# A change to a kernel

A Trainium2 kernel in raw Bass for eight cores. Each change is traced through the code before it is run; then its result is given, and at the end why.

## The inputs

From the reference program:

~~~python
kernel_name = 'mk_seq_postln_d1_jaxref_1024_d3841e'
def setup_inputs(seed: int = 0):
    np.random.seed(seed)
    _w = jnp.asarray
    def _L0_attn_setup():
        import jax, jax.numpy as jnp
        import numpy as np
        import math
        B, T, C = (2, 2048, 1024)
        H = 16
        D = C // H
        def alibi_slopes(n_heads):
            start = 2.0 ** (-2.0 ** (-(math.log2(n_heads) - 3)))
            return jnp.asarray([start * start ** i for i in range(n_heads)], dtype=jnp.float32)
        key = jax.random.key(seed)
        ks = jax.random.split(key, 6)
        x = jax.random.normal(ks[0], (B, T, C), dtype=jnp.float32)
        W_attn = jax.random.normal(ks[1], (C, 3 * C), dtype=jnp.float32) * 0.02
        b_attn = jnp.zeros((3 * C,), dtype=jnp.float32)
        W_proj = jax.random.normal(ks[2], (C, C), dtype=jnp.float32) * 0.02
        b_proj = jnp.zeros((C,), dtype=jnp.float32)
        temperature = jnp.ones((1,), dtype=jnp.float32) * 2.0
        return {'x': x, 'W_attn': W_attn, 'b_attn': b_attn, 'W_proj': W_proj, 'b_proj': b_proj, 'temperature': temperature}
    _L0_attn_in = _L0_attn_setup()
    def _L0_ffn_setup():
        import jax, jax.numpy as jnp
        import numpy as np
        D_IN, D_HID = (1024, 4096)
        def _ternary(key, shape):
            return jax.random.randint(key, shape, -1, 2).astype(jnp.float32)
        def _tlin(x, w, s):
            return jnp.einsum('bsi,oi->bso', x, w) * s
        key = jax.random.key(seed)
        ks = jax.random.split(key, 12)
        inv = lambda fan: 1.0 / np.sqrt(fan).astype(np.float32)
        return {'x': jax.random.normal(ks[0], (4, 2048, D_IN), dtype=jnp.float32), 'w1_w': _ternary(ks[1], (D_HID, D_IN)), 'w1_s': jax.random.uniform(ks[2], (D_HID,), dtype=jnp.float32) * inv(D_IN), 'w2_w': _ternary(ks[3], (D_HID, D_IN)), 'w2_s': jax.random.uniform(ks[4], (D_HID,), dtype=jnp.float32) * inv(D_IN), 'h1_w': _ternary(ks[5], (D_HID, D_HID)), 'h1_s': jax.random.uniform(ks[6], (D_HID,), dtype=jnp.float32) * inv(D_HID), 'h2_w': _ternary(ks[7], (D_HID, D_HID)), 'h2_s': jax.random.uniform(ks[8], (D_HID,), dtype=jnp.float32) * inv(D_HID), 'w3_w': _ternary(ks[9], (D_IN, D_HID)), 'w3_s': jax.random.uniform(ks[10], (D_IN,), dtype=jnp.float32) * inv(D_HID)}
    _L0_ffn_in = _L0_ffn_setup()
    _d = {
        "L0_attn_x": _L0_attn_in["x"],
        "L0_attn_W_attn": _L0_attn_in["W_attn"],
        "L0_attn_b_attn": _L0_attn_in["b_attn"],
        "L0_attn_W_proj": _L0_attn_in["W_proj"],
        "L0_attn_b_proj": _L0_attn_in["b_proj"],
        "L0_attn_temperature": _L0_attn_in["temperature"],
        "L0_ffn_w1_w": _L0_ffn_in["w1_w"],
        "L0_ffn_w1_s": _L0_ffn_in["w1_s"],
        "L0_ffn_w2_w": _L0_ffn_in["w2_w"],
        "L0_ffn_w2_s": _L0_ffn_in["w2_s"],
        "L0_ffn_h1_w": _L0_ffn_in["h1_w"],
        "L0_ffn_h1_s": _L0_ffn_in["h1_s"],
        "L0_ffn_h2_w": _L0_ffn_in["h2_w"],
        "L0_ffn_h2_s": _L0_ffn_in["h2_s"],
        "L0_ffn_w3_w": _L0_ffn_in["w3_w"],
        "L0_ffn_w3_s": _L0_ffn_in["w3_s"],
    }
    _x0 = _d["L0_attn_x"]
    _d["L0_attn_x"] = jax.random.normal(jax.random.fold_in(jax.random.key(seed), 1), (4, 4096, 1024), dtype=_x0.dtype)
    del _x0
    return _d
~~~

## The kernel

This version passes the check below. Parts that the changes do not touch are left out, as marked.

~~~python
import math
import contextlib
import numpy as np
import ml_dtypes
import concourse.bass as bass
import concourse.mybir as mybir
from concourse.bass_utils import run_bass_kernel_spmd
F32 = mybir.dt.float32
BF16 = mybir.dt.bfloat16
AX = mybir.AxisListType
ALU = mybir.AluOpType
ACT = mybir.ActivationFunctionType
bf16 = ml_dtypes.bfloat16
B, T, C, H, D, HID = 4, 4096, 1024, 16, 64, 4096
NT = 2048
SUBS = ([0, 3, 4, 7, 8, 11, 12, 15], [1, 2, 5, 6, 9, 10, 13, 14])
NEG = -1.0e30
KTJ = [j // 2 + 1 for j in range(16)]
NSLOT = 5
P1 = [(j, ch, list(range(2 * ch, min(2 * ch + 2, KTJ[j]))))
      for j in range(16) for ch in range((KTJ[j] + 1) // 2)]
P2 = [(J, 2 * ktp) for J in range(4) for ktp in range(4 * J + 4)]
P2_END = [4, 12, 24, 40]
N1, N2 = len(P1), len(P2)
ROUNDS = []
for _n, (_J, _kt) in enumerate(P2):
# ... lines 27 to 29 left out
NR = len(ROUNDS)
class Local:
    def __init__(self, sem):
        self.sem, self.n = sem, 0
    def inc(self, ins):
        self.n += 1
        ins.then_inc(self.sem, 1)
        return self.n
def _build():
    nc = bass.Bass("TRN2", target_bir_lowering=False)
    def inp(name, shape, dtype=F32):
        return nc.dram_tensor(name, list(shape), dtype, kind="ExternalInput")
    def scratch(name, shape, dtype):
        return nc.dram_tensor(name, list(shape), dtype, kind="Internal")
# ... lines 44 to 51 left out
    w1T = inp("w1T", [C, HID])
    w2T = inp("w2T", [C, HID])
    h1T = inp("h1T", [HID, HID])
    h2T = inp("h2T", [HID, HID])
    w3T = inp("w3T", [HID, C])
    w3s = inp("w3s", [C])
# ... lines 58 to 64 left out
    out_h = nc.dram_tensor("out", [NT, C], F32, kind="ExternalOutput")
# ... lines 66 to 68 left out
    x2_scr = scratch("x2_scr", [NT, C], F32)
    x2fm_scr = scratch("x2fm_scr", [8, 128, NT], BF16)
# ... lines 71 to 74 left out
    def sbP(name, shape, dtype):
        return ctx.enter_context(nc.sbuf_tensor(name, list(shape), dtype))
    def sb(name, shape, dtype):
        return stage.enter_context(nc.sbuf_tensor(name, list(shape), dtype))
# ... lines 79 to 86 left out
    psum = ctx.enter_context(nc.psum_tensor("ps", [128, 4096], F32))
    psum_bf = psum.bitcast(BF16)
    def bank(i, p0=0, p1=128, off=0, n=512):
        return psum[p0:p1, 512 * i + off:512 * i + off + n]
    x_fm = sb("x_fm", [128, 8, T], BF16)
# ... lines 92 to 111 left out
    PT = [sb(f"PT{i}", [128, 1024], BF16) for i in range(2)]
# ... lines 113 to 133 left out
    a_buf = sb("a_buf", [128, 32, 1024], BF16)
    b_buf = sb("b_buf", [128, 32, 1024], BF16)
    x2fm_p = sb("x2fm_p", [128, 8, 1024], BF16)
    w1c = [sb(f"w1c{i}", [128, 8, 128], BF16) for i in range(2)]
    w2c = [sb(f"w2c{i}", [128, 8, 128], BF16) for i in range(2)]
    hc = [sb(f"hc{i}", [128, 16, 128], BF16) for i in range(2)]
    w3c = [sb(f"w3c{i}", [128, C], BF16) for i in range(2)]
    w3s_bc = sb("w3s_bc", [128, C], F32)
    silu_t = sb("silu_t", [128, 1024], F32)
    x2r = [sb(f"x2r{i}", [128, C], F32) for i in range(2)]
    zbuf2 = sb("zbuf2", [128, 4, C], F32)
    lnst2 = sb("lnst2", [128, 24], F32)
    outb = sb("outb", [128, C], F32)
    zsq2 = silu_t
    stage.close()
    es = contextlib.ExitStack()
    def sem(name):
        return es.enter_context(nc.semaphore(name))
# ... lines 152 to 164 left out
    s_p2, s_exp, s_pv, s_yev = sem("p2"), sem("exp"), sem("pv"), sem("yev")
# ... lines 166 to 172 left out
    s_var, s_sqrt = sem("var"), sem("sqrt")
# ... lines 174 to 176 left out
    s_w3s, s_x2l = sem("w3s"), sem("x2l")
    s_w12 = [sem("w120"), sem("w121")]
    s_hc = [sem("hc0"), sem("hc1")]
    s_w3c = [sem("w3c0"), sem("w3c1")]
    s_g1, s_g2, s_silu, s_glu = sem("g1"), sem("g2"), sem("silu"), sem("glu")
    s_hmm, s_gelu = sem("hmm"), sem("gelu")
    s_w3m, s_w3e, s_dloc = sem("w3m"), sem("w3e"), sem("dloc")
    s_x2r = [sem("x2r0"), sem("x2r1")]
    s_var2, s_sqrt2, s_ob, s_out = sem("var2"), sem("sqrt2"), sem("ob"), sem("out")
    def barrier(e, k):
        e.drain().then_inc(s_bar, 1)
        e.wait_ge(s_bar, 5 * k)
    def barrier_sync(e, k):
        e.nop().then_inc(s_bar, 1)
        e.wait_ge(s_bar, 5 * k)
    def a_gpsimd(e):
        for c in range(8):
            e.dma_start(out=x_fm[:, c, :], in_=xT_b[128 * c:128 * c + 128, :]).then_inc(s_ldx[c], 16)
            e.dma_start(out=Wa_sb[:, c, :], in_=W_attn[128 * c:128 * c + 128, :]).then_inc(s_ldx[c], 16)
        for c in range(8):
            e.dma_start(out=xo_fm[:, c, :], in_=xT_own[128 * c:128 * c + 128, :]).then_inc(s_xo, 16)
    def a_sync(e):
        e.dma_start(out=scales[:], in_=scales_in[:]).then_inc(s_small, 16)
        e.dma_start(out=tstat[0:1, 0:1], in_=temp[None, :]).then_inc(s_small, 16)
        e.dma_start(out=bq_f[:], in_=bqk_in[:, 0, :]).then_inc(s_small, 16)
        e.dma_start(out=bk_sb[:], in_=bqk_in[:, 1, :]).then_inc(s_small, 16)
# ... lines 203 to 206 left out
        e.dma_start(out=sbc[:], in_=vec_scr[16:17, 0:128].rearrange("a (p b) -> (a p) b", p=128)).then_inc(s_sbc, 16)
        e.dma_start(out=bv_bc[:], in_=b_attn[None, 2 * C:3 * C].broadcast_to([128, C])).then_inc(s_bv, 16)
        for oc in range(8):
            e.wait_ge(s_aev, 8 * oc + 8)
# ... lines 211 to 219 left out
    def a_tensor(e):
        g = 0
        for kind, n_j, W_off, x_src in (("K", 8, C, x_fm), ("Q", 4, 0, xo_fm)):
            for oc in range(8):
                for j in range(n_j):
# ... lines 225 to 228 left out
                    for c in range(8):
                        if g == 0:
                            e.wait_ge(s_ldx[c], 32)
                        mm = e.matmul(bank(g % 2), Wa_sb[:, c, W_off + 128 * oc:W_off + 128 * oc + 128],
                                      x_src[:, c, 512 * j:512 * j + 512], start=(c == 0), stop=(c == 7))
                    mm.then_inc(s_amm, 1)
                    g += 1
        for jt in range(32):
# ... lines 237 to 287 left out
    def slot_loads(h):
        return 96 * (h // NSLOT) + 80
    def slot_ready(h):
        return 96 * (h // NSLOT) + 96
# ... lines 292 to 298 left out
        def load_head(h):
            i = h % NSLOT
            if h >= NSLOT:
                e.wait_ge(s_pv, N2 * (h - NSLOT + 1))
            e.dma_start(out=Kh[i][0:64, :], in_=K_scr[h]).then_inc(s_slot[i], 16)
            e.dma_start(out=Kh[i][64:68, :], in_=biasrows[h]).then_inc(s_slot[i], 16)
            e.dma_start(out=Qh[i][0:64, :], in_=Q_scr[h]).then_inc(s_slot[i], 16)
            e.dma_start(out=Qh[i][64:68, :], in_=qinit[:]).then_inc(s_slot[i], 16)
            e.dma_start(out=Vh[i][:], in_=V_scr.rearrange("(kt p) (hh d) -> p kt hh d", p=128, d=65)[:, :, h, :]).then_inc(s_slot[i], 16)
# ... lines 308 to 340 left out
        def p1_max(h, J):
            if J == 0:
                e.wait_ge(s_mbf, h + 1)
            if 4 * h + J >= 1:
                e.wait_ge(s_mrow, 4 * h + J)
            for jj in range(4):
                mm = e.transpose(psum_bf[0:1, 7 * 1024 + 128 * jj:7 * 1024 + 128 * (jj + 1)],
                                 Mcols_bf[:, 4 * J + jj:4 * J + jj + 1], id_bf[:])
            mm.then_inc(s_mtr, 1)
        def pv(h, n):
            J, kt0 = P2[n]
            e.wait_ge(s_exp, N2 * h + n + 1)
            if kt0 == 0 and 4 * h + J >= 1:
                e.wait_ge(s_yev, 2 * (4 * h + J))
            for u in range(2):
                mm = e.matmul(bank(6, p1=65), Vh[h % NSLOT][:, kt0 + u, :], PT[n % 2][:, 512 * u:512 * u + 512],
                              start=(kt0 + u == 0), stop=(kt0 + u == 8 * J + 7))
            mm.then_inc(s_pv, 1)
# ... lines 359 to 412 left out
    def b_scalar(e):
        for h in range(H + 1):
            for r, (what, n) in enumerate(ROUNDS):
                if h < H and r >= N1:
                    J = r - N1
# ... lines 418 to 428 left out
    def ln_finalize(e, ln, loc, s_v, s_s, k):
        e.wait_ge(loc.sem, loc.n)
        loc.inc(e.tensor_scalar_mul(ln[:, 0:8], ln[:, 0:8], 1.0 / C))
        e.wait_ge(loc.sem, loc.n)
        loc.inc(e.tensor_tensor(ln[:, 8:12], ln[:, 0:4], ln[:, 0:4], ALU.mult))
        e.wait_ge(loc.sem, loc.n)
        loc.inc(e.tensor_tensor(ln[:, 4:8], ln[:, 4:8], ln[:, 8:12], ALU.subtract))
        e.wait_ge(loc.sem, loc.n)
        loc.inc(e.tensor_scalar_add(ln[:, 4:8], ln[:, 4:8], 1e-5))
        e.wait_ge(loc.sem, loc.n)
        e.reciprocal(ln[:, 8:12], ln[:, 4:8]).then_inc(s_v, 1)
        e.wait_ge(s_s, k + 1)
        loc.inc(e.tensor_tensor(ln[:, 16:20], ln[:, 12:16], ln[:, 12:16], ALU.mult))
        e.wait_ge(loc.sem, loc.n)
        loc.inc(e.tensor_tensor(ln[:, 16:20], ln[:, 16:20], ln[:, 4:8], ALU.mult))
        e.wait_ge(loc.sem, loc.n)
        loc.inc(e.tensor_scalar(ln[:, 16:20], ln[:, 16:20], -0.5, 1.5, ALU.mult, ALU.add))
        e.wait_ge(loc.sem, loc.n)
        loc.inc(e.tensor_tensor(ln[:, 20:24], ln[:, 12:16], ln[:, 16:20], ALU.mult))
        e.wait_ge(loc.sem, loc.n)
# ... lines 449 to 464 left out
    def c_sync(e):
        e.wait_ge(s_rec, 1)
        e.dma_start(out=vec_scr[0:16, :], in_=recips[:]).then_inc(s_recw, 16)
        for k in range(16):
            e.wait_ge(s_x2, k + 1)
            e.dma_start(out=x2_scr[128 * k:128 * k + 128, :], in_=x2t[k % 2][:]).then_inc(s_x2w[k % 2], 16)
            e.wait_ge(s_fm, k + 1)
            e.dma_start(out=x2fm_scr[:, :, 128 * k:128 * k + 128].rearrange("c p m -> p c m"), in_=fm_stage[:]).then_inc(s_fmw, 16)
    def c_tensor(e):
        def tail(k):
            e.wait_ge(s_x2b, k + 1)
            if k >= 1:
                e.wait_ge(s_fm, k)
            for c in range(8):
                mm = e.transpose(psum_bf[0:128, 6 * 1024 + 128 * c:6 * 1024 + 128 * (c + 1)],
                                 x2bf[k % 2][:, 128 * c:128 * c + 128], id_bf[:])
            mm.then_inc(s_tr, 1)
# ... lines 482 to 498 left out
        def tail(k):
            e.wait_ge(s_x2, k + 1)
            if k >= 2:
                e.wait_ge(s_tr, k - 1)
            e.copy(x2bf[k % 2][:], x2t[k % 2][:]).then_inc(s_x2b, 1)
            e.wait_ge(s_tr, k + 1)
            if k >= 1:
                e.wait_ge(s_fmw, 16 * k)
            e.copy(fm_stage[:], psum_bf[0:128, 6 * 1024:6 * 1024 + 1024]).then_inc(s_fm, 1)
        for tg in range(4):
# ... lines 509 to 515 left out
    def c_vector(e):
        loc = Local(s_cloc)
        def tail(k):
            q = k % 4
            if k >= 2:
                e.wait_ge(s_x2w[k % 2], 16 * (k // 2))
                e.wait_ge(s_x2b, k - 1)
            e.tensor_scalar(x2t[k % 2][:], zbuf[:, q, :], lnsnap[:, q:q + 1], lnsnap[:, 4 + q:5 + q],
                            ALU.subtract, ALU.mult).then_inc(s_x2, 1)
        e.wait_ge(s_sums, 256)
        e.reciprocal(recips[:], sums_all[:]).then_inc(s_rec, 1)
        for tt in range(16):
            tg, q = tt // 4, tt % 4
# ... lines 529 to 532 left out
            if tt >= 3:
                e.wait_ge(s_cmm, 2 * (tt - 2))
            e.tensor_tensor(y_n[tt % 3][:], ytile[tt % 3][:], rtile[tt % 3][:], ALU.mult).then_inc(s_yn, 1)
            e.wait_ge(s_xot[tt % 2], 16 * (tt // 2 + 1))
            if tt == 0:
                e.wait_ge(s_wp, 32)
            else:
                e.wait_ge(s_cev, 2 * tt)
            e.tensor_tensor(xb_t[:], xo_t[tt % 2][:], bproj_bc[:], ALU.add).then_inc(s_xb, 1)
            e.wait_ge(s_xb, tt + 1)
            if tg >= 1:
                e.wait_ge(s_x2, tt - 3)
            for nh in range(2):
                e.wait_ge(s_cmm, 2 * tt + nh + 1)
                e.tensor_tensor(zbuf[:, q, 512 * nh:512 * nh + 512], bank(2 * (tt % 3) + nh),
                                xb_t[:, 512 * nh:512 * nh + 512], ALU.add).then_inc(s_cev, 1)
            e.wait_ge(s_cev, 2 * tt + 2)
            loc.inc(e.reduce_sum(lnst[:, q:q + 1], zbuf[:, q, :], axis=AX.X))
# ... lines 551 to 553 left out
            if q == 3:
                ln_finalize(e, lnst, loc, s_var, s_sqrt, tg)
                if tg >= 1:
                    e.wait_ge(s_x2, 4 * tg)
                loc.inc(e.tensor_copy(lnsnap[:, 0:4], lnst[:, 0:4]))
                loc.inc(e.tensor_copy(lnsnap[:, 4:8], lnst[:, 20:24]))
# ... lines 560 to 562 left out
    def d_gpsimd(e):
        for p in range(2):
            for o in range(32):
                n = 32 * p + o
                if n >= 2:
                    e.wait_ge(s_g2, 2 * (n - 1))
                e.dma_start(out=w1c[o % 2][:], in_=w1T[:, 128 * o:128 * o + 128].rearrange("(c q) m -> q c m", q=128)).then_inc(s_w12[o % 2], 16)
                e.dma_start(out=w2c[o % 2][:], in_=w2T[:, 128 * o:128 * o + 128].rearrange("(c q) m -> q c m", q=128)).then_inc(s_w12[o % 2], 16)
            for li, hT in enumerate((h1T, h2T)):
                for k in range(64):
                    o, half = k // 2, k % 2
                    n = 128 * p + 64 * li + k
                    if n >= 2:
                        e.wait_ge(s_hmm, n - 1)
                    e.dma_start(out=hc[k % 2][:], in_=hT[2048 * half:2048 * half + 2048, 128 * o:128 * o + 128]
                                .rearrange("(c q) m -> q c m", q=128)).then_inc(s_hc[k % 2], 16)
            for tg in range(2):
                for c in range(32):
                    n = 64 * p + 32 * tg + c
                    if n >= 2:
                        e.wait_ge(s_w3m, n - 1)
                    e.dma_start(out=w3c[c % 2][:], in_=w3T[128 * c:128 * c + 128, :]).then_inc(s_w3c[c % 2], 16)
    def d_sync(e):
        for i in range(2):
            e.wait_ge(s_x2w[i], 128)
        e.wait_ge(s_fmw, 256)
        e.dma_start(out=w3s_bc[:], in_=w3s[None, :].broadcast_to([128, C])).then_inc(s_w3s, 16)
        for p in range(2):
            if p == 1:
                e.wait_ge(s_g2, 64)
            e.dma_start(out=x2fm_p[:], in_=x2fm_scr[:, :, 1024 * p:1024 * p + 1024].rearrange("c p2 m -> p2 c m")).then_inc(s_x2l, 16)
            for tg in range(2):
                G = 2 * p + tg
                for q in range(4):
                    n = 4 * G + q
                    if n >= 2:
                        e.wait_ge(s_w3e, 2 * (n - 1))
                    e.dma_start(out=x2r[q % 2][:], in_=x2_scr[128 * n:128 * n + 128, :]).then_inc(s_x2r[q % 2], 16)
                for q in range(4):
                    n = 4 * G + q
                    e.wait_ge(s_ob, n + 1)
                    e.dma_start(out=out_h[128 * n:128 * n + 128, :], in_=outb[:]).then_inc(s_out, 16)
        e.wait_ge(s_out, 256)
    def d_tensor(e):
        for p in range(2):
            for o in range(32):
                e.wait_ge(s_w12[o % 2], 32 * (16 * p + o // 2 + 1))
                if o == 0:
                    e.wait_ge(s_x2l, 16 * (p + 1))
                for ts in range(2):
                    n = 64 * p + 2 * o + ts
                    if o >= 1:
                        e.wait_ge(s_silu, n - 1)
                    elif p == 1:
                        e.wait_ge(s_w3e, 16)
                    for c in range(8):
                        mm = e.matmul(bank(ts), w1c[o % 2][:, c, :], x2fm_p[:, c, 512 * ts:512 * ts + 512],
                                      start=(c == 0), stop=(c == 7))
                    mm.then_inc(s_g1, 1)
                    if o >= 1:
                        e.wait_ge(s_glu, n - 1)
                    for c in range(8):
                        mm = e.matmul(bank(2 + ts), w2c[o % 2][:, c, :], x2fm_p[:, c, 512 * ts:512 * ts + 512],
                                      start=(c == 0), stop=(c == 7))
                    mm.then_inc(s_g2, 1)
            for li, src in enumerate((a_buf, b_buf)):
                for k in range(64):
                    o, half = k // 2, k % 2
                    e.wait_ge(s_hc[k % 2], 16 * (64 * p + 32 * li + k // 2 + 1))
                    for ts in range(2):
                        if half == 0:
                            n = 128 * p + 64 * li + 2 * o + ts
                            if n >= 2:
                                e.wait_ge(s_gelu, n - 1)
                            if li == 0 and o == 0 and p == 1:
                                e.wait_ge(s_w3e, 16)
                        for c in range(16):
                            kk = 16 * half + c
                            if ts == 0 and o == 0:
                                if li == 0:
                                    e.wait_ge(s_glu, 64 * p + 2 * kk + 2)
                                else:
                                    e.wait_ge(s_gelu, 128 * p + 2 * kk + 2)
                            mm = e.matmul(bank(4 + ts), hc[k % 2][:, c, :], src[:, kk, 512 * ts:512 * ts + 512],
                                          start=(kk == 0), stop=(kk == 31))
                    mm.then_inc(s_hmm, 1)
            for tg in range(2):
                G = 2 * p + tg
                for c in range(32):
                    e.wait_ge(s_w3c[c % 2], 16 * (16 * G + c // 2 + 1))
                    if tg == 0:
                        e.wait_ge(s_gelu, 128 * p + 64 + 2 * c + 2)
                    for q in range(4):
                        for nh in range(2):
                            if c == 0:
                                if tg == 1:
                                    e.wait_ge(s_w3e, 8 * (G - 1) + 2 * q + nh + 1)
                                elif q < 2:
                                    e.wait_ge(s_silu, 64 * (p + 1))
                                    e.wait_ge(s_glu, 64 * (p + 1))
                                elif q == 2:
                                    e.wait_ge(s_gelu, 128 * (p + 1))
                                elif p == 1:
                                    e.wait_ge(s_w3e, 16)
                            mm = e.matmul(bank(2 * q + nh), a_buf[:, c, 512 * tg + 128 * q:512 * tg + 128 * q + 128],
                                          w3c[c % 2][:, 512 * nh:512 * nh + 512], start=(c == 0), stop=(c == 31))
                    mm.then_inc(s_w3m, 1)
    def d_scalar(e):
        for p in range(2):
            for o in range(32):
                for ts in range(2):
                    n = 64 * p + 2 * o + ts
                    e.wait_ge(s_g1, n + 1)
                    if n >= 2:
                        e.wait_ge(s_glu, n - 1)
                    if p == 1 and o == 0 and ts == 0:
                        e.wait_ge(s_ob, 8)
                    e.activation(silu_t[:, 512 * ts:512 * ts + 512], bank(ts), ACT.Silu, scale=scales[:, 0, o:o + 1]).then_inc(s_silu, 1)
            for li, dst in enumerate((b_buf, a_buf)):
                for o in range(32):
                    e.wait_ge(s_hmm, 128 * p + 64 * li + 2 * o + 2)
                    for ts in range(2):
                        e.activation(dst[:, o, 512 * ts:512 * ts + 512], bank(4 + ts), ACT.Gelu,
                                     scale=scales[:, 2 + li, o:o + 1]).then_inc(s_gelu, 1)
            for tg in range(2):
                e.wait_ge(s_var2, 2 * p + tg + 1)
                e.activation(lnst2[:, 12:16], lnst2[:, 8:12], ACT.Sqrt).then_inc(s_sqrt2, 1)
    def d_vector(e):
        loc = Local(s_dloc)
        loc.inc(e.memset(lnst2[:], 0.5))
        e.wait_ge(s_w3s, 16)
        for p in range(2):
            for o in range(32):
                for ts in range(2):
                    n = 64 * p + 2 * o + ts
                    e.wait_ge(s_g2, n + 1)
                    e.wait_ge(s_silu, n + 1)
                    if p == 1 and o == 0 and ts == 0:
                        e.wait_ge(s_w3m, 64)
                    e.scalar_tensor_tensor(a_buf[:, o, 512 * ts:512 * ts + 512], bank(2 + ts), scales[:, 1, o:o + 1],
                                           silu_t[:, 512 * ts:512 * ts + 512], ALU.mult, ALU.mult).then_inc(s_glu, 1)
            for tg in range(2):
                G = 2 * p + tg
                e.wait_ge(s_w3m, 32 * (G + 1))
                for q in range(4):
                    n = 4 * G + q
                    e.wait_ge(s_x2r[q % 2], 16 * (n // 2 + 1))
                    if G >= 1:
                        e.wait_ge(s_ob, n - 3)
                    for nh in range(2):
                        loc.inc(e.scalar_tensor_tensor(zbuf2[:, q, 512 * nh:512 * nh + 512], bank(2 * q + nh), 1.0,
                                                       w3s_bc[:, 512 * nh:512 * nh + 512], ALU.mult, ALU.mult))
                        e.wait_ge(loc.sem, loc.n)
                        e.tensor_tensor(zbuf2[:, q, 512 * nh:512 * nh + 512], zbuf2[:, q, 512 * nh:512 * nh + 512],
                                        x2r[q % 2][:, 512 * nh:512 * nh + 512], ALU.add).then_inc(s_w3e, 1)
                    e.wait_ge(s_w3e, 2 * n + 2)
                    loc.inc(e.reduce_sum(lnst2[:, q:q + 1], zbuf2[:, q, :], axis=AX.X))
                    e.wait_ge(loc.sem, loc.n)
                    loc.inc(e.tensor_tensor_reduce(out=zsq2[:], in0=zbuf2[:, q, :], in1=zbuf2[:, q, :], scale=1.0, scalar=0.0,
                                                   op0=ALU.mult, op1=ALU.add, accum_out=lnst2[:, 4 + q:5 + q]))
                ln_finalize(e, lnst2, loc, s_var2, s_sqrt2, G)
                for q in range(4):
                    n = 4 * G + q
                    if n >= 1:
                        e.wait_ge(s_out, 16 * n)
                    e.tensor_scalar(outb[:], zbuf2[:, q, :], lnst2[:, q:q + 1], lnst2[:, 20 + q:21 + q],
                                    ALU.subtract, ALU.mult).then_inc(s_ob, 1)
    with nc.Block() as block:
        @block.tensor
        def _(e):
            a_tensor(e)
            barrier(e, 1)
            b_tensor(e)
            barrier(e, 2)
            c_tensor(e)
            barrier(e, 3)
            d_tensor(e)
        @block.vector
        def _(e):
            a_vector(e)
            barrier(e, 1)
            b_vector(e)
            barrier(e, 2)
            c_vector(e)
            barrier(e, 3)
            d_vector(e)
        @block.scalar
        def _(e):
            a_scalar(e)
            barrier(e, 1)
            b_scalar(e)
            barrier(e, 2)
            c_scalar(e)
            barrier(e, 3)
            d_scalar(e)
        @block.gpsimd
        def _(e):
            a_gpsimd(e)
            barrier(e, 1)
            barrier(e, 2)
            c_gpsimd(e)
            barrier(e, 3)
            d_gpsimd(e)
        @block.sync
        def _(e):
            a_sync(e)
            barrier_sync(e, 1)
            b_sync(e)
            barrier_sync(e, 2)
            c_sync(e)
            barrier_sync(e, 3)
            d_sync(e)
# ... lines 775 to 779 left out
_SLOPES = [_slope0 * _slope0 ** i for i in range(H)]
# ... lines 781 to 787 left out
        kk = kbase + np.arange(512)[None, :]
# ... lines 789 to 814 left out
_NC = None
def kernel(L0_attn_x, L0_attn_W_attn, L0_attn_b_attn, L0_attn_W_proj,
# ... lines 817 to 820 left out
    if _NC is None:
        _NC = _build()
# ... lines 823 to 850 left out
        b, half = c // 2, c % 2
# ... lines 852 to 861 left out
    res = run_bass_kernel_spmd(nc, in_maps, core_ids=list(range(8)))
    out = np.empty((B, T, C), dtype=np.float32)
    for c in range(8):
        b, half = c // 2, c % 2
# ... lines 866 to 871 left out
~~~

## The check

Each version is built for the chip and then run in the instruction-level simulator with its race detector on. The run must end, and the outputs must be finite and agree with the reference within bounds. A version can fail by a data race, a semaphore race, a deadlock, NaN or inf, wrong values, a read of memory that it has not written, or a refusal by the build. The simulator fills memory that was never written with NaN and refuses most reads of bytes that still belong to an earlier tile.

## Change 1, to the kernel above

~~~diff
--- before.py
+++ after.py
@@ -28,6 +28,17 @@
     if _n + 1 == P2_END[_J]:
         ROUNDS.append(("end", _J))
 NR = len(ROUNDS)
+NW = 6
+WSLOTS = []
+for _p in range(2):
+    WSLOTS += [("w12", _p, o) for o in range(32)]
+    WSLOTS += [("h", _p, k) for k in range(128)]
+    WSLOTS += [("w3", _p, k) for k in range(16)]
+WIDX = {w: n for n, w in enumerate(WSLOTS)}
+WVAL, _tot = [], [0] * NW
+for _n, _w in enumerate(WSLOTS):
+    _tot[_n % NW] += 32 if _w[0] == "w12" else 16
+    WVAL.append(_tot[_n % NW])
 class Local:
     def __init__(self, sem):
         self.sem, self.n = sem, 0
@@ -133,19 +144,19 @@
     stage = contextlib.ExitStack()
     a_buf = sb("a_buf", [128, 32, 1024], BF16)
     b_buf = sb("b_buf", [128, 32, 1024], BF16)
-    x2fm_p = sb("x2fm_p", [128, 8, 1024], BF16)
-    w1c = [sb(f"w1c{i}", [128, 8, 128], BF16) for i in range(2)]
-    w2c = [sb(f"w2c{i}", [128, 8, 128], BF16) for i in range(2)]
-    hc = [sb(f"hc{i}", [128, 16, 128], BF16) for i in range(2)]
-    w3c = [sb(f"w3c{i}", [128, C], BF16) for i in range(2)]
+    b_f32 = b_buf.bitcast(F32)
+    x2fm = sb("x2fm", [128, 8, NT], BF16)
+    wring = [sb(f"wring{i}", [128, 2048], BF16) for i in range(NW)]
     w3s_bc = sb("w3s_bc", [128, C], F32)
     silu_t = sb("silu_t", [128, 1024], F32)
-    x2r = [sb(f"x2r{i}", [128, C], F32) for i in range(2)]
-    zbuf2 = sb("zbuf2", [128, 4, C], F32)
-    lnst2 = sb("lnst2", [128, 24], F32)
-    outb = sb("outb", [128, C], F32)
-    zsq2 = silu_t
+    lnst2 = sb("lnst2", [128, 48], F32)
+    junk = sb("junk", [128, 1024], BF16)
+    outb = [sb(f"outb{i}", [128, C], F32) for i in range(2)]
     stage.close()
+    def zrow(q, half=None):
+        return b_f32[:, 2 * q:2 * q + 2, :] if half is None else b_f32[:, 2 * q + half, :]
+    def resid(q, half=None):
+        return b_f32[:, 16 + 2 * q:18 + 2 * q, :] if half is None else b_f32[:, 16 + 2 * q + half, :]
     es = contextlib.ExitStack()
     def sem(name):
         return es.enter_context(nc.semaphore(name))
@@ -175,14 +186,13 @@
     s_x2w = [sem("x2w0"), sem("x2w1")]
     s_fmw = sem("fmw")
     s_w3s, s_x2l = sem("w3s"), sem("x2l")
-    s_w12 = [sem("w120"), sem("w121")]
-    s_hc = [sem("hc0"), sem("hc1")]
-    s_w3c = [sem("w3c0"), sem("w3c1")]
+    s_w = [sem(f"w{i}") for i in range(NW)]
     s_g1, s_g2, s_silu, s_glu = sem("g1"), sem("g2"), sem("silu"), sem("glu")
-    s_hmm, s_gelu = sem("hmm"), sem("gelu")
-    s_w3m, s_w3e, s_dloc = sem("w3m"), sem("w3e"), sem("dloc")
-    s_x2r = [sem("x2r0"), sem("x2r1")]
-    s_var2, s_sqrt2, s_ob, s_out = sem("var2"), sem("sqrt2"), sem("ob"), sem("out")
+    s_h0, s_h1, s_gelu = sem("h0"), sem("h1"), sem("gelu")
+    s_w3m, s_w3q, s_w3e, s_dloc = sem("w3m"), sem("w3q"), sem("w3e"), sem("dloc")
+    s_res, s_zadd, s_sq = sem("res"), sem("zadd"), sem("sq")
+    s_var2, s_sqrt2, s_fin, s_ob = sem("var2"), sem("sqrt2"), sem("fin"), sem("ob")
+    s_out = [sem("out0"), sem("out1")]
     def barrier(e, k):
         e.drain().then_inc(s_bar, 1)
         e.wait_ge(s_bar, 5 * k)
@@ -560,173 +570,243 @@
                 e.wait_ge(loc.sem, loc.n)
         for k in range(12, 16):
             tail(k)
+    def slot_used(n):
+        kind, p, k = WSLOTS[n]
+        if kind == "w12":
+            return s_g2, 64 * p + 2 * k + 2
+        if kind == "h":
+            return s_h1, 128 * p + k + 1
+        if k % 8 == 7:
+            return s_w3q, 8 * (2 * p + k // 8) + 8
+        return s_w3m, 7 * (2 * p + k // 8) + k % 8 + 1
     def d_gpsimd(e):
-        for p in range(2):
-            for o in range(32):
-                n = 32 * p + o
-                if n >= 2:
-                    e.wait_ge(s_g2, 2 * (n - 1))
-                e.dma_start(out=w1c[o % 2][:], in_=w1T[:, 128 * o:128 * o + 128].rearrange("(c q) m -> q c m", q=128)).then_inc(s_w12[o % 2], 16)
-                e.dma_start(out=w2c[o % 2][:], in_=w2T[:, 128 * o:128 * o + 128].rearrange("(c q) m -> q c m", q=128)).then_inc(s_w12[o % 2], 16)
-            for li, hT in enumerate((h1T, h2T)):
-                for k in range(64):
-                    o, half = k // 2, k % 2
-                    n = 128 * p + 64 * li + k
-                    if n >= 2:
-                        e.wait_ge(s_hmm, n - 1)
-                    e.dma_start(out=hc[k % 2][:], in_=hT[2048 * half:2048 * half + 2048, 128 * o:128 * o + 128]
-                                .rearrange("(c q) m -> q c m", q=128)).then_inc(s_hc[k % 2], 16)
-            for tg in range(2):
-                for c in range(32):
-                    n = 64 * p + 32 * tg + c
-                    if n >= 2:
-                        e.wait_ge(s_w3m, n - 1)
-                    e.dma_start(out=w3c[c % 2][:], in_=w3T[128 * c:128 * c + 128, :]).then_inc(s_w3c[c % 2], 16)
+        for n, (kind, p, k) in enumerate(WSLOTS):
+            w = wring[n % NW]
+            if n >= NW:
+                e.wait_ge(*slot_used(n - NW))
+            if kind == "w12":
+                for i, wT in enumerate((w1T, w2T)):
+                    e.dma_start(out=w[:, 1024 * i:1024 * i + 1024].rearrange("q (c m) -> q c m", m=128),
+                                in_=wT[:, 128 * k:128 * k + 128].rearrange("(c q) m -> q c m", q=128)).then_inc(s_w[n % NW], 16)
+            elif kind == "h":
+                hT, o, half = (h1T, h2T)[k // 64], (k % 64) // 2, k % 2
+                e.dma_start(out=w.rearrange("q (c m) -> q c m", m=128),
+                            in_=hT[2048 * half:2048 * half + 2048, 128 * o:128 * o + 128]
+                            .rearrange("(c q) m -> q c m", q=128)).then_inc(s_w[n % NW], 16)
+            else:
+                nh, c4 = k // 8, k % 8
+                e.dma_start(out=w.rearrange("q (c m) -> q c m", m=512),
+                            in_=w3T[512 * c4:512 * c4 + 512, 512 * nh:512 * nh + 512]
+                            .rearrange("(c q) m -> q c m", q=128)).then_inc(s_w[n % NW], 16)
     def d_sync(e):
         for i in range(2):
             e.wait_ge(s_x2w[i], 128)
         e.wait_ge(s_fmw, 256)
+        for p in range(2):
+            e.dma_start(out=x2fm[:, :, 1024 * p:1024 * p + 1024],
+                        in_=x2fm_scr[:, :, 1024 * p:1024 * p + 1024].rearrange("c p2 m -> p2 c m")).then_inc(s_x2l, 16)
         e.dma_start(out=w3s_bc[:], in_=w3s[None, :].broadcast_to([128, C])).then_inc(s_w3s, 16)
         for p in range(2):
-            if p == 1:
-                e.wait_ge(s_g2, 64)
-            e.dma_start(out=x2fm_p[:], in_=x2fm_scr[:, :, 1024 * p:1024 * p + 1024].rearrange("c p2 m -> p2 c m")).then_inc(s_x2l, 16)
-            for tg in range(2):
-                G = 2 * p + tg
-                for q in range(4):
-                    n = 4 * G + q
-                    if n >= 2:
-                        e.wait_ge(s_w3e, 2 * (n - 1))
-                    e.dma_start(out=x2r[q % 2][:], in_=x2_scr[128 * n:128 * n + 128, :]).then_inc(s_x2r[q % 2], 16)
-                for q in range(4):
-                    n = 4 * G + q
-                    e.wait_ge(s_ob, n + 1)
-                    e.dma_start(out=out_h[128 * n:128 * n + 128, :], in_=outb[:]).then_inc(s_out, 16)
-        e.wait_ge(s_out, 256)
+            e.wait_ge(s_h1, 128 * p + 128)
+            for q in range(8):
+                n = 8 * p + q
+                e.dma_start(out=resid(q), in_=x2_scr[128 * n:128 * n + 128, :].rearrange("p (a b) -> p a b", a=2)).then_inc(s_res, 16)
+            for q in range(8):
+                n = 8 * p + q
+                e.wait_ge(s_ob, n + 1)
+                e.dma_start(out=out_h[128 * n:128 * n + 128, :], in_=outb[q % 2][:]).then_inc(s_out[q % 2], 16)
+        for i in range(2):
+            e.wait_ge(s_out[i], 128)
     def d_tensor(e):
         for p in range(2):
+            e.wait_ge(s_x2l, 16 * (p + 1))
             for o in range(32):
-                e.wait_ge(s_w12[o % 2], 32 * (16 * p + o // 2 + 1))
-                if o == 0:
-                    e.wait_ge(s_x2l, 16 * (p + 1))
+                sl = WIDX[("w12", p, o)]
+                e.wait_ge(s_w[sl % NW], WVAL[sl])
+                w = wring[sl % NW]
                 for ts in range(2):
                     n = 64 * p + 2 * o + ts
                     if o >= 1:
                         e.wait_ge(s_silu, n - 1)
                     elif p == 1:
-                        e.wait_ge(s_w3e, 16)
+                        e.wait_ge(s_w3e, 8 + ts + 1)
                     for c in range(8):
-                        mm = e.matmul(bank(ts), w1c[o % 2][:, c, :], x2fm_p[:, c, 512 * ts:512 * ts + 512],
+                        mm = e.matmul(bank(ts), w[:, 128 * c:128 * c + 128],
+                                      x2fm[:, c, 1024 * p + 512 * ts:1024 * p + 512 * ts + 512],
                                       start=(c == 0), stop=(c == 7))
                     mm.then_inc(s_g1, 1)
                     if o >= 1:
                         e.wait_ge(s_glu, n - 1)
+                    elif p == 1:
+                        e.wait_ge(s_w3e, 8 + 2 + ts + 1)
                     for c in range(8):
-                        mm = e.matmul(bank(2 + ts), w2c[o % 2][:, c, :], x2fm_p[:, c, 512 * ts:512 * ts + 512],
+                        mm = e.matmul(bank(2 + ts), w[:, 1024 + 128 * c:1024 + 128 * c + 128],
+                                      x2fm[:, c, 1024 * p + 512 * ts:1024 * p + 512 * ts + 512],
                                       start=(c == 0), stop=(c == 7))
                     mm.then_inc(s_g2, 1)
-            for li, src in enumerate((a_buf, b_buf)):
-                for k in range(64):
-                    o, half = k // 2, k % 2
-                    e.wait_ge(s_hc[k % 2], 16 * (64 * p + 32 * li + k // 2 + 1))
-                    for ts in range(2):
-                        if half == 0:
-                            n = 128 * p + 64 * li + 2 * o + ts
-                            if n >= 2:
-                                e.wait_ge(s_gelu, n - 1)
-                            if li == 0 and o == 0 and p == 1:
-                                e.wait_ge(s_w3e, 16)
-                        for c in range(16):
-                            kk = 16 * half + c
-                            if ts == 0 and o == 0:
-                                if li == 0:
-                                    e.wait_ge(s_glu, 64 * p + 2 * kk + 2)
-                                else:
-                                    e.wait_ge(s_gelu, 128 * p + 2 * kk + 2)
-                            mm = e.matmul(bank(4 + ts), hc[k % 2][:, c, :], src[:, kk, 512 * ts:512 * ts + 512],
-                                          start=(kk == 0), stop=(kk == 31))
-                    mm.then_inc(s_hmm, 1)
-            for tg in range(2):
-                G = 2 * p + tg
-                for c in range(32):
-                    e.wait_ge(s_w3c[c % 2], 16 * (16 * G + c // 2 + 1))
-                    if tg == 0:
+            for k in range(128):
+                li, o, half = k // 64, (k % 64) // 2, k % 2
+                src = (a_buf, b_buf)[li]
+                sl = WIDX[("h", p, k)]
+                e.wait_ge(s_w[sl % NW], WVAL[sl])
+                w = wring[sl % NW]
+                for ts in range(2):
+                    bk = 4 + 2 * (o % 2) + ts
+                    if half == 0:
+                        n = 128 * p + 64 * li + 2 * o + ts
+                        if n >= 4:
+                            e.wait_ge(s_gelu, n - 3)
+                        if li == 0 and o < 2 and p == 1:
+                            e.wait_ge(s_w3e, 16)
+                    for c in range(16):
+                        kk = 16 * half + c
+                        if ts == 0 and o == 0:
+                            if li == 0:
+                                e.wait_ge(s_glu, 64 * p + 2 * kk + 2)
+                            else:
+                                e.wait_ge(s_gelu, 128 * p + 2 * kk + 2)
+                        mm = e.matmul(bank(bk), w[:, 128 * c:128 * c + 128], src[:, kk, 512 * ts:512 * ts + 512],
+                                      start=(kk == 0), stop=(kk == 31))
+                    if ts == 1:
+                        mm.then_inc(s_h1, 1)
+                    elif half == 1:
+                        mm.then_inc(s_h0, 1)
+            for k in range(16):
+                nh, c4 = k // 8, k % 8
+                sl = WIDX[("w3", p, k)]
+                e.wait_ge(s_w[sl % NW], WVAL[sl])
+                w = wring[sl % NW]
+                for cc in range(4):
+                    c = 4 * c4 + cc
+                    if nh == 0:
                         e.wait_ge(s_gelu, 128 * p + 64 + 2 * c + 2)
-                    for q in range(4):
-                        for nh in range(2):
-                            if c == 0:
-                                if tg == 1:
-                                    e.wait_ge(s_w3e, 8 * (G - 1) + 2 * q + nh + 1)
-                                elif q < 2:
-                                    e.wait_ge(s_silu, 64 * (p + 1))
-                                    e.wait_ge(s_glu, 64 * (p + 1))
-                                elif q == 2:
-                                    e.wait_ge(s_gelu, 128 * (p + 1))
-                                elif p == 1:
-                                    e.wait_ge(s_w3e, 16)
-                            mm = e.matmul(bank(2 * q + nh), a_buf[:, c, 512 * tg + 128 * q:512 * tg + 128 * q + 128],
-                                          w3c[c % 2][:, 512 * nh:512 * nh + 512], start=(c == 0), stop=(c == 31))
+                    for q in range(8):
+                        if c == 0:
+                            if nh == 1:
+                                e.wait_ge(s_w3e, 16 * p + q + 1)
+                            elif q < 4:
+                                e.wait_ge(s_glu, 64 * (p + 1))
+                            elif q == 4:
+                                e.wait_ge(s_gelu, 128 * p + 126)
+                            elif q == 6:
+                                e.wait_ge(s_gelu, 128 * p + 128)
+                        mm = e.matmul(bank(q), a_buf[:, c, 128 * q:128 * q + 128], w[:, 512 * cc:512 * cc + 512],
+                                      start=(c == 0), stop=(c == 31))
+                        if c == 31:
+                            mm.then_inc(s_w3q, 1)
+                if c4 < 7:
                     mm.then_inc(s_w3m, 1)
     def d_scalar(e):
+        def square(p, q):
+            e.wait_ge(s_zadd, 16 * p + 8 + q + 1)
+            e.activation(junk[:].rearrange("p (a b) -> p a b", a=2), zrow(q), ACT.Square,
+                         accum_out=lnst2[:, 8 + q:9 + q]).then_inc(s_sq, 1)
+        def root(p):
+            e.wait_ge(s_var2, p + 1)
+            e.activation(lnst2[:, 24:32], lnst2[:, 16:24], ACT.Sqrt).then_inc(s_sqrt2, 1)
         for p in range(2):
             for o in range(32):
                 for ts in range(2):
                     n = 64 * p + 2 * o + ts
+                    m = 2 * o + ts
                     e.wait_ge(s_g1, n + 1)
                     if n >= 2:
                         e.wait_ge(s_glu, n - 1)
-                    if p == 1 and o == 0 and ts == 0:
-                        e.wait_ge(s_ob, 8)
                     e.activation(silu_t[:, 512 * ts:512 * ts + 512], bank(ts), ACT.Silu, scale=scales[:, 0, o:o + 1]).then_inc(s_silu, 1)
+                    if p == 1 and 1 <= m <= 8:
+                        square(0, m - 1)
+                    if p == 1 and m == 11:
+                        root(0)
             for li, dst in enumerate((b_buf, a_buf)):
                 for o in range(32):
-                    e.wait_ge(s_hmm, 128 * p + 64 * li + 2 * o + 2)
                     for ts in range(2):
-                        e.activation(dst[:, o, 512 * ts:512 * ts + 512], bank(4 + ts), ACT.Gelu,
+                        if ts == 0:
+                            e.wait_ge(s_h0, 64 * p + 32 * li + o + 1)
+                        else:
+                            e.wait_ge(s_h1, 128 * p + 64 * li + 2 * o + 2)
+                        if p == 1 and li == 0 and o == 0 and ts == 0:
+                            e.wait_ge(s_ob, 8)
+                        e.activation(dst[:, o, 512 * ts:512 * ts + 512], bank(4 + 2 * (o % 2) + ts), ACT.Gelu,
                                      scale=scales[:, 2 + li, o:o + 1]).then_inc(s_gelu, 1)
-            for tg in range(2):
-                e.wait_ge(s_var2, 2 * p + tg + 1)
-                e.activation(lnst2[:, 12:16], lnst2[:, 8:12], ACT.Sqrt).then_inc(s_sqrt2, 1)
+        for q in range(8):
+            square(1, q)
+        root(1)
     def d_vector(e):
         loc = Local(s_dloc)
-        loc.inc(e.memset(lnst2[:], 0.5))
         e.wait_ge(s_w3s, 16)
+        def scale_out(p, nh, q):
+            e.wait_ge(s_w3q, 16 * p + 8 * nh + q + 1)
+            e.scalar_tensor_tensor(zrow(q, nh), bank(q), 1.0, w3s_bc[:, 512 * nh:512 * nh + 512],
+                                   ALU.mult, ALU.mult).then_inc(s_w3e, 1)
+        def add_resid(p, nh, q):
+            e.wait_ge(s_w3e, 16 * p + 8 * nh + q + 1)
+            e.wait_ge(s_res, 128 * p + 16 * q + 16)
+            e.tensor_tensor_reduce(out=zrow(q, nh), in0=zrow(q, nh), in1=resid(q, nh), scale=1.0, scalar=0.0,
+                                   op0=ALU.add, op1=ALU.add,
+                                   accum_out=lnst2[:, 32 + 8 * nh + q:33 + 8 * nh + q]).then_inc(s_zadd, 1)
+        def var(p):
+            L = lnst2
+            e.wait_ge(s_zadd, 16 * p + 16)
+            e.wait_ge(s_sq, 8 * p + 8)
+            loc.inc(e.tensor_tensor(L[:, 0:8], L[:, 32:40], L[:, 40:48], ALU.add))
+            e.wait_ge(loc.sem, loc.n)
+            loc.inc(e.tensor_scalar_mul(L[:, 0:16], L[:, 0:16], 1.0 / C))
+            e.wait_ge(loc.sem, loc.n)
+            loc.inc(e.tensor_tensor(L[:, 16:24], L[:, 0:8], L[:, 0:8], ALU.mult))
+            e.wait_ge(loc.sem, loc.n)
+            loc.inc(e.tensor_tensor(L[:, 8:16], L[:, 8:16], L[:, 16:24], ALU.subtract))
+            e.wait_ge(loc.sem, loc.n)
+            loc.inc(e.tensor_scalar_add(L[:, 8:16], L[:, 8:16], 1e-5))
+            e.wait_ge(loc.sem, loc.n)
+            e.reciprocal(L[:, 16:24], L[:, 8:16]).then_inc(s_var2, 1)
+        def rsigma(p):
+            L = lnst2
+            e.wait_ge(s_sqrt2, p + 1)
+            loc.inc(e.tensor_tensor(L[:, 32:40], L[:, 24:32], L[:, 24:32], ALU.mult))
+            e.wait_ge(loc.sem, loc.n)
+            loc.inc(e.tensor_tensor(L[:, 32:40], L[:, 32:40], L[:, 8:16], ALU.mult))
+            e.wait_ge(loc.sem, loc.n)
+            loc.inc(e.tensor_scalar(L[:, 32:40], L[:, 32:40], -0.5, 1.5, ALU.mult, ALU.add))
+            e.wait_ge(loc.sem, loc.n)
+            loc.inc(e.tensor_tensor(L[:, 40:48], L[:, 24:32], L[:, 32:40], ALU.mult))
+        def normed(p, q):
+            n = 8 * p + q
+            if q == 0:
+                e.wait_ge(loc.sem, loc.n)
+            if n >= 2:
+                e.wait_ge(s_out[q % 2], 16 * (n // 2))
+            e.tensor_scalar(outb[q % 2].rearrange("p (a b) -> p a b", a=2), zrow(q), lnst2[:, q:q + 1],
+                            lnst2[:, 40 + q:41 + q], ALU.subtract, ALU.mult).then_inc(s_ob, 1)
         for p in range(2):
             for o in range(32):
                 for ts in range(2):
                     n = 64 * p + 2 * o + ts
+                    m = 2 * o + ts
                     e.wait_ge(s_g2, n + 1)
                     e.wait_ge(s_silu, n + 1)
-                    if p == 1 and o == 0 and ts == 0:
-                        e.wait_ge(s_w3m, 64)
                     e.scalar_tensor_tensor(a_buf[:, o, 512 * ts:512 * ts + 512], bank(2 + ts), scales[:, 1, o:o + 1],
                                            silu_t[:, 512 * ts:512 * ts + 512], ALU.mult, ALU.mult).then_inc(s_glu, 1)
-            for tg in range(2):
-                G = 2 * p + tg
-                e.wait_ge(s_w3m, 32 * (G + 1))
-                for q in range(4):
-                    n = 4 * G + q
-                    e.wait_ge(s_x2r[q % 2], 16 * (n // 2 + 1))
-                    if G >= 1:
-                        e.wait_ge(s_ob, n - 3)
-                    for nh in range(2):
-                        loc.inc(e.scalar_tensor_tensor(zbuf2[:, q, 512 * nh:512 * nh + 512], bank(2 * q + nh), 1.0,
-                                                       w3s_bc[:, 512 * nh:512 * nh + 512], ALU.mult, ALU.mult))
-                        e.wait_ge(loc.sem, loc.n)
-                        e.tensor_tensor(zbuf2[:, q, 512 * nh:512 * nh + 512], zbuf2[:, q, 512 * nh:512 * nh + 512],
-                                        x2r[q % 2][:, 512 * nh:512 * nh + 512], ALU.add).then_inc(s_w3e, 1)
-                    e.wait_ge(s_w3e, 2 * n + 2)
-                    loc.inc(e.reduce_sum(lnst2[:, q:q + 1], zbuf2[:, q, :], axis=AX.X))
-                    e.wait_ge(loc.sem, loc.n)
-                    loc.inc(e.tensor_tensor_reduce(out=zsq2[:], in0=zbuf2[:, q, :], in1=zbuf2[:, q, :], scale=1.0, scalar=0.0,
-                                                   op0=ALU.mult, op1=ALU.add, accum_out=lnst2[:, 4 + q:5 + q]))
-                ln_finalize(e, lnst2, loc, s_var2, s_sqrt2, G)
-                for q in range(4):
-                    n = 4 * G + q
-                    if n >= 1:
-                        e.wait_ge(s_out, 16 * n)
-                    e.tensor_scalar(outb[:], zbuf2[:, q, :], lnst2[:, q:q + 1], lnst2[:, 20 + q:21 + q],
-                                    ALU.subtract, ALU.mult).then_inc(s_ob, 1)
+                    if p == 1:
+                        if m < 8:
+                            add_resid(0, 1, m)
+                        elif m == 10:
+                            var(0)
+                        elif m == 12:
+                            rsigma(0)
+                        elif 14 <= m < 22:
+                            normed(0, m - 14)
+            for q in range(8):
+                scale_out(p, 0, q)
+            for q in range(8):
+                add_resid(p, 0, q)
+            for q in range(8):
+                scale_out(p, 1, q)
+        for q in range(8):
+            add_resid(1, 1, q)
+        var(1)
+        rsigma(1)
+        for q in range(8):
+            normed(1, q)
     with nc.Block() as block:
         @block.tensor
         def _(e):
~~~

### Trace

1. The diff in order, without judgement.
- Globals: `NW = 6`, `WSLOTS`, `WIDX` and cumulative `WVAL`.
- Buffers: `x2fm` (all of NT), `wring` and two `outb` replace the old weight tiles, `x2r` and `zbuf2`. `zrow` and `resid` are fp32 views of `b_buf`. `lnst2` grows to 48 columns.
- Semaphores: `s_w[6]`, `s_h0`, `s_h1`, `s_w3q`, `s_res`, `s_zadd`, `s_sq`, `s_out[2]`. `s_fin` is created and not used in the printed lines. `s_x2l` stays.
- `d_gpsimd`: one ring of weight DMAs. `d_sync`: two x2fm loads up front, eight residual loads per pass.
- `d_tensor`: h groups alternate banks 4,5 and 6,7; w3 runs by column half over banks 0 to 7.
- `d_scalar` and `d_vector`: squares, root and normalisation of pass 0 move into pass 1.

2. Space. Old stage D tiles: 64+64+16+4+4+8+4+4+4+8+16+4 = 200 KiB, plus 96 bytes. New: 64+64+32+24+4+4+2+8 = 202 KiB, plus 192 bytes. Growth is 2 KiB and 96 bytes. The persistent tiles are in left-out lines, so the total cannot be formed.

3. Weight ring. Slots 0 to 5 take w12 o=0..5, and each `WVAL` is 32. Slot 6 goes to `wring[0]` after `slot_used(0)` = `s_g2 >= 2`, both w2 matmul groups of o=0, with `WVAL[6] = 64`. A mid trip: slot 32, the first h, lies in ring 2 and waits for slot 26: `s_g2 >= 54`, the 54th increment from o=26. The last slot, n=351 (w3, p=1, k=15), waits for slot 345 (k=9): `s_w3m >= 7*3+1+1 = 23`; increments per half are 7, so 21 before this half and k=8, k=9 make 23. Could a mix of increments meet a wait on `s_w[i]`? The next DMA on one ring index is issued only after the matmuls that waited for the full previous count. The two DMAs of a w12 slot are waited for together at +32. This is closed.

4. x2fm loads. The sync queue issues, for p=0 and p=1 with no wait between:
`e.dma_start(out=x2fm[:, :, 1024 * p:1024 * p + 1024], ...).then_inc(s_x2l, 16)`.
The tensor side does `e.wait_ge(s_x2l, 16 * (p + 1))`, so p=0 waits for 16 and then streams `x2fm[:, c, 0:512]`. Formerly the p=1 load sat behind `e.wait_ge(s_g2, 64)`, issued after every pass-0 reader; that wait went with the removed block. Can 16 be reached before the p=0 load has landed?

5. The Trainium skill's DMA page states that the engines of one DMA finish independently, each posting a +1, and that two DMAs in flight on one semaphore let a wait for the first one's count pass on the second one's early increments. It also states that completion is not FIFO per issuing engine. With both loads in flight the count can be, say, 12 from the first and 4 from the second: 16, while four engines' shares of the p=0 half are missing. Is something else holding the first matmul? Its other wait is `s_w[0] >= 32`, which concerns weights only. Barrier 3 and the `s_x2w`/`s_fmw` waits precede both issues. Nothing in the printed code separates the two. The wait for 16 can be met by different increments, and no line closes it. The wait for 32 in pass 1 is the total and is sound.

6. Residual loads. After `s_h1 >= 128`, eight DMAs for q=0..7 each add 16 to `s_res` back to back. The vector waits `s_res >= 128 * p + 16 * q + 16`: 16 for q=0, 64 for q=3, 128 for q=7. Only the last is a total; the first seven have the same fault as step 5. Across passes, 128 is reached before pass 1 loads start, since these follow `s_ob` waits for 1..8, which come after the q=7 add.

7. Is the overlay of `b_buf` ordered? `resid` rows 16..31 are loaded after `s_h1 >= 128*p+128`, the last h2 matmul; TensorE completes matmuls in program order, so all b_buf reads are done. `zrow` writes wait on `s_w3q`, later still. In pass 1 the first Gelu into `b_buf` waits `s_ob >= 8`, after normed q=7, which read `zrow` last; the squares ran earlier, before var. This holds.

8. PSUM. Pass 1 w1 at ts=0 uses bank 0 after `s_w3e >= 9`, which is scale_out(0,1,0) of bank 0; bank 3 waits for 12. For h, n=4 (o=2, bank 4) waits `s_gelu >= 1`, the Gelu of bank 4. For w3, q=4 waits 128p+126, covering o=30 (banks 4 and 5), and q=6 waits for 128, covering o=31. Half nh=1, bank q, waits `s_w3e >= 16p+q+1`. The banks are closed.

9. Statistics. The `memset` of `lnst2` is gone. `var` reads 32:48, written by both add_resid halves, and 8:16, written by the squares, with waits for `s_zadd` 16p+16 and `s_sq` 8p+8. Every column it reads has a writer first. Columns 24:32 are written by `root` before rsigma's `s_sqrt2` wait.

10. Progress. Pass 0 tail work sits inside pass 1: the square at m=1 waits for `s_zadd >= 9`, produced by the vector at m=0 after its GLU of m=0, which needs `s_silu` 65 only. Root at m=11 follows var at m=10; rsigma at m=12 needs GLU 12, whose silu follows the root and needs GLU 10, already done. No cycle appears. Outputs use one semaphore per `outb` buffer: n=2 waits 16 on `s_out[0]`, with one store in flight each, which is sound.

11. Weighing. Step 5 is met first: the loads are unordered on every schedule, though stale data depends on timing, and the ambiguous wait itself is always present. Step 6 repeats it with `s_res`. The resulting read could also be described as a data race, but its cause is a shared semaphore count. The unformed space total leaves a small chance of a build refusal. The forecast is a semaphore race on `s_x2l`, with `s_res` next.

Verdict before the run: it fails with a semaphore race (chance of passing: 9 in 100).

### Result

The version failed with a semaphore race.

~~~text
SemaphoreRace: PE (I-9039) waits for semaphore $169 x2l >= 16, which can be met by SP (I-28856) (incremented it to 16) and also by SP (I-28857) (incremented it to 32): on hardware the wait may pass after either.
~~~

## Trying a fix

Steps 4 and 5 found this: PE's wait for `x2l >= 16` can be met by SP (I-28856), likely the p=0 load, or SP (I-28857), likely p=1's. Each load needs its own count. Step 6's `s_res` repeats the slip, so each q gets one too.

~~~diff
--- before.py
+++ after.py
@@ -186,10 +186,12 @@
     s_x2w = [sem("x2w0"), sem("x2w1")]
     s_fmw = sem("fmw")
-    s_w3s, s_x2l = sem("w3s"), sem("x2l")
+    s_w3s = sem("w3s")
+    s_x2l = [sem(f"x2l{i}") for i in range(2)]
     s_w = [sem(f"w{i}") for i in range(NW)]
     s_g1, s_g2, s_silu, s_glu = sem("g1"), sem("g2"), sem("silu"), sem("glu")
     s_h0, s_h1, s_gelu = sem("h0"), sem("h1"), sem("gelu")
     s_w3m, s_w3q, s_w3e, s_dloc = sem("w3m"), sem("w3q"), sem("w3e"), sem("dloc")
-    s_res, s_zadd, s_sq = sem("res"), sem("zadd"), sem("sq")
+    s_res = [sem(f"res{i}") for i in range(8)]
+    s_zadd, s_sq = sem("zadd"), sem("sq")
     s_var2, s_sqrt2, s_fin, s_ob = sem("var2"), sem("sqrt2"), sem("fin"), sem("ob")
     s_out = [sem("out0"), sem("out1")]
@@ -605,5 +607,5 @@
         for p in range(2):
             e.dma_start(out=x2fm[:, :, 1024 * p:1024 * p + 1024],
-                        in_=x2fm_scr[:, :, 1024 * p:1024 * p + 1024].rearrange("c p2 m -> p2 c m")).then_inc(s_x2l, 16)
+                        in_=x2fm_scr[:, :, 1024 * p:1024 * p + 1024].rearrange("c p2 m -> p2 c m")).then_inc(s_x2l[p], 16)
         e.dma_start(out=w3s_bc[:], in_=w3s[None, :].broadcast_to([128, C])).then_inc(s_w3s, 16)
         for p in range(2):
@@ -611,5 +613,5 @@
             for q in range(8):
                 n = 8 * p + q
-                e.dma_start(out=resid(q), in_=x2_scr[128 * n:128 * n + 128, :].rearrange("p (a b) -> p a b", a=2)).then_inc(s_res, 16)
+                e.dma_start(out=resid(q), in_=x2_scr[128 * n:128 * n + 128, :].rearrange("p (a b) -> p a b", a=2)).then_inc(s_res[q], 16)
             for q in range(8):
                 n = 8 * p + q
@@ -620,5 +622,5 @@
     def d_tensor(e):
         for p in range(2):
-            e.wait_ge(s_x2l, 16 * (p + 1))
+            e.wait_ge(s_x2l[p], 16)
             for o in range(32):
                 sl = WIDX[("w12", p, o)]
@@ -741,5 +743,5 @@
         def add_resid(p, nh, q):
             e.wait_ge(s_w3e, 16 * p + 8 * nh + q + 1)
-            e.wait_ge(s_res, 128 * p + 16 * q + 16)
+            e.wait_ge(s_res[q], 16 * p + 16)
             e.tensor_tensor_reduce(out=zrow(q, nh), in0=zrow(q, nh), in1=resid(q, nh), scale=1.0, scalar=0.0,
                                    op0=ALU.add, op1=ALU.add,
~~~

Each `s_x2l[p]` gets one DMA. Each `s_res[q]` gets a second only after `s_ob` reaches 8, behind the pass 0 adds, so 16 and 32 name one load each. Eight more semaphores should fit. The first stop may hide a data race in the overlay of `b_buf`, in `lnst2`, or between successive squares writing `junk`. The orders recounted for the first two hold, so a pass is more likely than not. Chance of passing: 73 in 100.

The patched version failed with a data race.

~~~text
RaceCondition: Single-core race (core 0)
WRITE(junk) without proper synchronization with prior op WRITE(junk) which is Activation instruction #1031, but this WRITE is only synchronized with Activation instructions through #1030.
Prior Instruction I-27014 : ACT Activation out=[dt.bfloat16@junk_set:[[1024, 128], [1, 1024]], dt.float32@lnst2_set+8:[[48, 128], [1, 1]]] in=[dt.float32@b_buf_set:[[16384, 128], [1, 1024]], 0, 1, 0] func=ActivationFunctionType.Square  update:S[sq]++1
Current Instruction I-27019 : ACT Activation out=[dt.bfloat16@junk_set:[[1024, 128], [1, 1024]], dt.float32@lnst2_set+9:[[48, 128], [1, 1]]] in=[dt.float32@b_buf_set+1024:[[16384, 128], [1, 1024]], 0, 1, 0] func=ActivationFunctionType.Square  update:S[sq]++1
~~~

### A second try, on top of the first

The first try's patch held: no semaphore race is reported, and a data race that the first stop hid now shows. I-27014 and I-27019 are Activation squares. Their accumulator columns `lnst2_set+8` and `+9` make them q=0 and q=1, and both write all of `junk`. The second is ordered only through instruction #1030, while the first is #1031. `square` waits for `s_zadd`, which follows the vector engine's add; at m=2 the silu's `s_glu` wait reaches back to an earlier silu. Neither covers the previous square, so issue order is left, which is no completion wait. Change 1 set this off by introducing `square` over one `junk` tile. Each square needs the one before it complete: `s_sq >= 8 * p + q` counts exactly those. One wait in `square` also covers the back-to-back calls `square(1, q)`, and a second `junk` tile would need more space.

~~~diff
--- before.py
+++ after.py
@@ -702,4 +702,6 @@
         def square(p, q):
             e.wait_ge(s_zadd, 16 * p + 8 + q + 1)
+            if 8 * p + q >= 1:
+                e.wait_ge(s_sq, 8 * p + q)
             e.activation(junk[:].rearrange("p (a b) -> p a b", a=2), zrow(q), ACT.Square,
                          accum_out=lnst2[:, 8 + q:9 + q]).then_inc(s_sq, 1)
~~~

Before the square (p, q), exactly 8p+q squares have been issued, so the wait names the immediately preceding one, is always reachable and adds no semaphore or space. It waits only for earlier work on its own engine, so no cycle arises. The rewrites of `lnst2`, `outb` and the `b_buf` overlay each have a completion wait on recount. The remaining risk is an unseen same-engine overlap or a value fault behind this race. Chance of passing: 84 in 100.

The patched version passed the check.

The run confirms that, with the per-load counts in place, the wait on `s_sq` closes the last reported fault; the patched version was not run on a chip. The patch cures the `x2fm` fault. The `s_res` split was not tested alone. No printed line reads `junk`, so the `s_sq` wait guards only its overwrite. In whatever order two squares' writes to `junk` land, no printed result changes, so this wait satisfies the race detector and protects no output; the counts of the first try are what protect values on a chip.

## Why change 1 failed

The deciding rule is on the Trainium skill's DMA page: the engines of one DMA finish independently, each adding 1, so a later DMA in flight can fill an earlier one's count. By the same page a chip could be harmed: pass 0 could read part of `x2fm` before it lands. Before the change, the p=1 load stood behind `e.wait_ge(s_g2, 64)`, which needs pass 0's matmuls, and they had waited for the first load.

The second fault has another rule: issue order on one engine is not a completion wait. An Activation instruction that rewrites a buffer must be ordered after the earlier writer's completion, here by a wait on the count that the earlier square raises. Before the change, the squares' scratch was `zsq2` on the vector engine, and each rewrite stood behind a wait on `loc.sem` that counted the one before.

The trace in hindsight. The forecast of a semaphore race on `s_x2l` was right. Steps 4 and 5 decided it, and their points hold: one semaphore, two unseparated loads and the removed `s_g2` wait.

Step 10 is false at "which needs `s_silu` 65 only": the GLU of m=0 in pass 1 has n=64 and also waits for `s_g2` 65. The ordering it argued still holds.

Step 6's fault on `s_res` is not named by any message. Its counts 16, 64 and 128 recount correctly, and the patched version gives each q its own semaphore.

The trace missed a fault that the first one hid. Step 9 followed the columns of `lnst2` that the squares write, but not the `junk` tile that they all write. The run after the first try stopped there.

Step 2 leaves the space total open because lines are left out. The build got through to a simulated race, so that doubt is settled for the failing version.

To carry over. When a change issues DMAs back to back that a wait used to separate, check that no wait on their shared semaphore expects a partial count. Give each load its own semaphore, or wait for the total of all loads in flight. Check throwaway outputs too: for the race detector, a scratch tile in SBUF that several instructions rewrite needs each rewrite ordered after the completion of the one before, even on one engine and even where nothing reads the tile.
